# A closing GpSimd elementwise add into the hold scratch after the ordered gather, scatter and routing work

A Trainium2 kernel in raw Bass, reviewed for correctness before it was run.

## The reference

~~~python
import numpy as np
import jax
import jax.numpy as jnp
def _softmax(x, axis=-1):
    return jax.nn.softmax(x, axis=axis)
def _gelu(x):
    return jax.nn.gelu(x, approximate=True)
def _silu(x):
    return jax.nn.silu(x)
def _sigmoid(x):
    return jax.nn.sigmoid(x)
def _layernorm(x, axis=-1, eps=1e-05):
    m = jnp.mean(x, axis=axis, keepdims=True)
    v = jnp.var(x, axis=axis, keepdims=True)
    return (x - m) / jnp.sqrt(v + eps)
def _scatter_add(tgt, idx, src, axis=0):
    return tgt.at[idx].add(src)
def _segment_sum(src, seg, n):
    return jax.ops.segment_sum(src, seg, n)
kernel_name = 'mk_xattn_ffn_d1_seqx_r4_e65c50'
def setup_inputs(seed: int=0):
    np.random.seed(seed)
    _w = jnp.asarray
    def _rec_inputs():
        import jax
        import jax.numpy as jnp
        _rk = jax.random.key(seed)
        x = -0.000125 + 0.9999 * jax.random.normal(jax.random.fold_in(_rk, 1), (4, 512, 512), jnp.float32)
        _lenS = 512 - jax.random.randint(jax.random.fold_in(_rk, 7), (4,), 0, max(1, 512 // 4) + 1, jnp.int32)
        _lenS2 = 512 - jax.random.randint(jax.random.fold_in(_rk, 8), (4,), 0, max(1, 512 // 4) + 1, jnp.int32)
        fside_BxS2xS2_0 = -3.05549e-07 + 0.0199987 * jax.random.normal(jax.random.fold_in(_rk, 11), (4, 512, 512), jnp.float32)
        _ctx_1024P = jax.random.normal(jax.random.fold_in(_rk, 12), (4, 16, 256), jnp.float32)
        _ctx_1024c = jax.random.dirichlet(jax.random.fold_in(_rk, 512), 0.3 * jnp.ones((16,), jnp.float32), (4, 512))
        _ctx_1024t = jnp.einsum('bsk,bkd->bsd', _ctx_1024c, _ctx_1024P)
        _ctx_1024t = _ctx_1024t * jax.lax.rsqrt(jnp.mean(jnp.square(_ctx_1024t)) + 1e-12) * 0.953939
        ctx_1024 = 6.82029e-06 + 0.0200006 * (_ctx_1024t + 0.3 * jax.random.normal(jax.random.fold_in(_rk, 612), (4, 512, 256), jnp.float32))
        return (x, fside_BxS2xS2_0, ctx_1024)
    x, fside_BxS2xS2_0, ctx_1024 = _rec_inputs()
    def _L0_xattn_setup():
        import jax, jax.numpy as jnp
        import numpy as np
        EPS = 1e-06
        QMAX = 127.0
        def _smooth_quant_linear(x, w):
            amax_x = jnp.max(jnp.abs(x), axis=0)
            amax_w = jnp.max(jnp.abs(w), axis=0)
            s = jnp.sqrt(jnp.maximum(amax_x, EPS) / jnp.maximum(amax_w, EPS))
            s = jnp.maximum(s, EPS)
            xs = x / s
            ws = w * s
            x_scale = jnp.maximum(jnp.max(jnp.abs(xs), axis=-1, keepdims=True), EPS) / QMAX
            w_scale = jnp.maximum(jnp.max(jnp.abs(ws), axis=-1, keepdims=True), EPS) / QMAX
            x_q = jnp.clip(jnp.round(xs / x_scale), -QMAX, QMAX)
            w_q = jnp.clip(jnp.round(ws / w_scale), -QMAX, QMAX)
            return x_q @ w_q.T * x_scale * w_scale.T
        def _expert_forward(xe, guw, dw):
            h = _smooth_quant_linear(xe, guw)
            gate, up = jnp.split(h, 2, axis=-1)
            a = jax.nn.silu(gate) * up
            return _smooth_quant_linear(a, dw)
        key = jax.random.key(seed)
        k1, k2, k3 = jax.random.split(key, 3)
        E, T, D, I = (8, 512, 512, 256)
        x = jax.random.normal(k1, (E, T, D), dtype=jnp.float32)
        gate_up_weight = jax.random.normal(k2, (E, 2 * I, D), dtype=jnp.float32) * 0.02
        down_weight = jax.random.normal(k3, (E, D, I), dtype=jnp.float32) * 0.02
        return {'x': x, 'gate_up_weight': gate_up_weight, 'down_weight': down_weight}
    _L0_xattn_all = _L0_xattn_setup()
    _L0_xattn_in = {k: v for k, v in _L0_xattn_all.items() if k in ()}
    del _L0_xattn_all
    def _L0_ffn_setup():
        import jax, jax.numpy as jnp
        import numpy as np
        NUM_EXPERTS = 8
        EXPERTS_PER_TOK = 2
        key = jax.random.key(seed)
        k1, k2, k3, k4, k5 = jax.random.split(key, 5)
        B, T, D, F, E = (4, 256, 512, 256, NUM_EXPERTS)
        return {'x': jax.random.normal(k1, (B, T, D), dtype=jnp.float32), 'router_w': jax.random.normal(k2, (D, E), dtype=jnp.float32) * 0.02, 'gate_proj': jax.random.normal(k3, (E, D, F), dtype=jnp.float32) * 0.02, 'up_proj': jax.random.normal(k4, (E, D, F), dtype=jnp.float32) * 0.02, 'down_proj': jax.random.normal(k5, (E, F, D), dtype=jnp.float32) * 0.02}
    _L0_ffn_all = _L0_ffn_setup()
    _L0_ffn_in = {k: v for k, v in _L0_ffn_all.items() if k in ('router_w', 'gate_proj', 'up_proj', 'down_proj')}
    del _L0_ffn_all
    return {'x': x, 'fside_BxS2xS2_0': fside_BxS2xS2_0, 'ctx_1024': ctx_1024, 'L0_ffn_router_w': _L0_ffn_in['router_w'], 'L0_ffn_gate_proj': _L0_ffn_in['gate_proj'], 'L0_ffn_up_proj': _L0_ffn_in['up_proj'], 'L0_ffn_down_proj': _L0_ffn_in['down_proj']}
def reference(x, fside_BxS2xS2_0, ctx_1024, L0_ffn_router_w, L0_ffn_gate_proj, L0_ffn_up_proj, L0_ffn_down_proj):
    import jax
    import jax.numpy as jnp
    def _L0_xattn_ref(x, gate_up_weight, down_weight):
        import jax, jax.numpy as jnp
        import numpy as np
        EPS = 1e-06
        QMAX = 127.0
        def _smooth_quant_linear(x, w):
            amax_x = jnp.max(jnp.abs(x), axis=0)
            amax_w = jnp.max(jnp.abs(w), axis=0)
            s = jnp.sqrt(jnp.maximum(amax_x, EPS) / jnp.maximum(amax_w, EPS))
            s = jnp.maximum(s, EPS)
            xs = x / s
            ws = w * s
            x_scale = jnp.maximum(jnp.max(jnp.abs(xs), axis=-1, keepdims=True), EPS) / QMAX
            w_scale = jnp.maximum(jnp.max(jnp.abs(ws), axis=-1, keepdims=True), EPS) / QMAX
            x_q = jnp.clip(jnp.round(xs / x_scale), -QMAX, QMAX)
            w_q = jnp.clip(jnp.round(ws / w_scale), -QMAX, QMAX)
            return x_q @ w_q.T * x_scale * w_scale.T
        def _expert_forward(xe, guw, dw):
            h = _smooth_quant_linear(xe, guw)
            gate, up = jnp.split(h, 2, axis=-1)
            a = jax.nn.silu(gate) * up
            return _smooth_quant_linear(a, dw)
        return jax.vmap(_expert_forward)(x, gate_up_weight, down_weight)
    def _L0_ffn_ref(x, router_w, gate_proj, up_proj, down_proj):
        import jax, jax.numpy as jnp
        import numpy as np
        NUM_EXPERTS = 8
        EXPERTS_PER_TOK = 2
        E, K = (NUM_EXPERTS, EXPERTS_PER_TOK)
        scores = jnp.einsum('btd,de->bte', x, router_w).astype(jnp.float32)
        routing_weights, routing_idx = jax.lax.top_k(jax.nn.softmax(scores, axis=-1), K)
        routing_weights = (routing_weights / jnp.sum(routing_weights, axis=-1, keepdims=True)).astype(x.dtype)
        onehot = jax.nn.one_hot(routing_idx, E, dtype=x.dtype)
        dispatch_mask = jnp.sum(onehot, axis=2)
        combine_weights = jnp.einsum('btke,btk->bte', onehot, routing_weights)
        dispatched = x[:, :, None, :] * dispatch_mask[..., None]
        gate = jnp.einsum('bted,edf->btef', dispatched, gate_proj)
        up = jnp.einsum('bted,edf->btef', dispatched, up_proj)
        act = jax.nn.silu(gate) * up
        expert_out = jnp.einsum('btef,efd->bted', act, down_proj)
        return jnp.einsum('bted,bte->btd', expert_out, combine_weights)
    x = x + _L0_xattn_ref(_layernorm(x, axis=-1), fside_BxS2xS2_0, ctx_1024)
    x = x + _L0_ffn_ref(_layernorm(x, axis=-1), L0_ffn_router_w, L0_ffn_gate_proj, L0_ffn_up_proj, L0_ffn_down_proj)
    return x
_drawn_inputs = setup_inputs
def setup_inputs(seed=0):
    import zlib
    import numpy as np
    out = dict(_drawn_inputs(seed))
    spreads = {}
    factors = {}
    for name, (base, spread) in spreads.items():
        noise = np.random.default_rng([zlib.crc32(name.encode()), seed]).standard_normal(out[name].shape)
        drawn = base * np.exp(spread * noise) if base else spread * noise
        out[name] = jnp.asarray(drawn.astype(out[name].dtype))
    for name, factor in factors.items():
        out[name] = (out[name] * factor).astype(out[name].dtype)
    return out
~~~

## The kernel before

This version passed the check below.

Parts that the change does not touch are left out, as marked.

~~~python
from contextlib import ExitStack
from functools import partial
import concourse.bass as bass
from concourse import mybir
F32 = mybir.dt.float32
F16 = mybir.dt.float16
BF16 = mybir.dt.bfloat16
I32 = mybir.dt.int32
ALU = mybir.AluOpType
ACT = mybir.ActivationFunctionType
AX = mybir.AxisListType
P = 128
LN_EPS = 1e-5
EPS = 1e-6
QMAX = 127.0
ROUND = 12582912.0
X_SCALE = 256.0
A_SCALE = 16.0
C_SCALE = 1024.0
LEAST = 1e30
def in_order(text):
    return [(entry.rsplit(" ", 1)[0], int(entry.rsplit(" ", 1)[1])) for entry in text.split(", ")]
EARLY = 9
SP_ORDER = in_order(
# ... lines 25 to 31 left out
POOL_ORDER = in_order(
# ... lines 33 to 40 left out
DVE_ORDER = in_order(
# ... lines 42 to 53 left out
ACT_ORDER = in_order(
# ... lines 55 to 68 left out
PE_ORDER = in_order(
# ... lines 70 to 83 left out
FILLERS = {
# ... lines 85 to 88 left out
class Signals:
    def __init__(self, nc, ctx):
        self.nc, self.ctx, self.made = nc, ctx, {}
    def __call__(self, name):
        if name not in self.made:
            self.made[name] = self.ctx.enter_context(self.nc.semaphore(name))
# ... lines 95 to 122 left out
def block_kernel(nc, x, w1, w2, router_w, gate_w, up_w, down_w, out):
    B, T, D = x.shape
    O1 = w1.shape[1]
    I = w2.shape[2]
    E, _, F = gate_w.shape
    J = T // P
    C = D // P
    IC = I // P
    FC = F // P
    NT = B * J
    N = B * T
    TOPK = 2
    TILES = (N * TOPK + E * (P - 1)) // P
    K = TOPK
    SLOTS = P // E
    MOST = TILES - EARLY
    GROUPS = [(0, 1), (2,), (3,)]
    group_of = {b: g for g, members in enumerate(GROUPS) for b in members}
    PHASES = ([(0, 0, EARLY, GROUPS[0])] if EARLY else []) + [(len(GROUPS) - 1, EARLY, MOST, range(B))]
    assert O1 == T == D and 2 * I == O1 and C * F == FC * D and E * SLOTS == P and SLOTS * P >= N
    assert EARLY * P <= len(GROUPS[0]) * T * TOPK - E * (P - 1) + P - 1 and B * J == NT and (K + 1) * P <= 512
    tokens_dram = nc.dram_tensor("tokens", (N + P, D), F32).ap()
    with ExitStack() as ctx:
        def sb(name, shape, dt):
            return ctx.enter_context(nc.sbuf_tensor(name, shape, dt))
        def ps(name):
            return ctx.enter_context(nc.psum_tensor(name, [P, 2, 512], F32))
        sem = Signals(nc, ctx)
        TOKEN_ROWS = 3
# ... lines 152 to 163 left out
        scores = sb("scores", [P, NT, E], F32)
        gather_at = sb("gather_at", [P, TILES], I32)
        scatter_at = sb("scatter_at", [P, TILES], I32)
        slot_weight = sb("slot_weight", [P, TILES], F32)
        expert_at = sb("expert_at", [P, TILES], I32)
        scatter_after = sb("scatter_after", [P, TILES], I32)
        bank_t, bank_r, bank_q, bank_h = ps("bank_t"), ps("bank_r"), ps("bank_q"), ps("bank_h")
        hold_p = sb("hold_p", [P, TILES], F32)
        hold_v = sb("hold_v", [P, 1], F32)
        preference = sb("preference", [P, E], F32)
        pad_row = sb("pad_row", [P, TILES], F32)
        tile_number = sb("tile_number", [P, TILES], F32)
        expert_base = sb("expert_base", [P, E], F32)
        no_later = sb("no_later", [P, E, E], F32)
# ... lines 178 to 204 left out
        valid = sb("valid", [P, 2], F32)
        tile_onehot = sb("tile_onehot", [P, TILES], F16)
        before_e = sb("before_e", [P, E, E], F32)
        ends = sb("ends", [P, E], F32)
        left = sb("left", [P, E], F32)
        sorted_out = sb("sorted_out", [P, 5, TILES], F32)
        unused = sb("unused", [P, TILES], F32)
        row_of_slot = sb("row_of_slot", [P, TILES], F32)
        weight_sum = sb("weight_sum", [P, TILES], F32)
        def hold(pool, i):
            pool.tensor_tensor(hold_p[:, i:i + 1], identf[:, 0:1], identf[:, 0:1], ALU.add)
        def spread(ap, shape, axis):
            return ap.unsqueeze(axis).to_broadcast(shape)
        part1 = ExitStack()
        def tmp(name, shape, dt):
            return part1.enter_context(nc.sbuf_tensor(name, shape, dt))
# ... lines 221 to 249 left out
        with ExitStack() as inputs:
            x_in = inputs.enter_context(nc.sbuf_tensor("x_in", [P, J, D], F32))
# ... lines 252 to 279 left out
        pool_order = [stage for stage in pool_order if stage not in waiting] + [("gather", EARLY + n) for n in range(1, J)]
        to_scatter = waiting + [("scatter", i) for i in range(EARLY, TILES)]
        LAST = TILES - 1
        act_order.append(("x high", EARLY))
        dve_order.append(("x low", EARLY))
        for i in range(EARLY, TILES):
            if i + J < TILES:
                pool_order.append(("gather", i + J))
            for _ in range(2 if to_scatter[0] not in waiting and i % 3 == 0 else 1):
                if to_scatter and to_scatter[0][1] <= i:
                    pool_order.append(to_scatter.pop(0))
            if EARLY + 2 <= i < LAST:
                act_order.append(("take y", i - 2))
            if i + 1 < TILES:
                pe_order.append(("x low", i + 1))
                act_order.append(("x high", i + 1))
# ... lines 296 to 326 left out
        IN_STAGE = 6 if EARLY else 0
# ... lines 328 to 336 left out
        NUMBERS = 4 + B + 1 + len(PHASES) + 4 + 2
# ... lines 338 to 346 left out
        def _(sp):
# ... lines 348 to 358 left out
                else:
                    for n in range(2):
                        half = slice(n * D // 2, (n + 1) * D // 2)
                        sp.dma_start(w1_in[:, :, half], w1_dram[b][:, :, half]).then_inc(sem(f"w1_half{n}"), 16)
            def load_w2(b):
                if b > 0:
                    ring_q.done(sp, "w2 transposed", IC - 1, b - 1)
                sp.dma_start(w2_in[:, :, 0:I], w2_dram[b]).then_inc(sem("w2_in"), 16)
            def load_x_again(b):
                if b == 0:
                    sp.wait_ge(sem("pad_stored"), 16)
                else:
                    sp.wait_ge(sem(f"x1_stored{b - 1}"), 16)
                    sp.wait_ge(sem("xn2_ready"), upto(b - 1, J))
                    ring_q.done(sp, "tokens", 1, 2 * b - 1)
                sp.dma_start(x1[:], x_dram[b]).then_inc(sem("x_again"), 16)
            def load_expert(k):
                if k >= 3:
                    sp.wait_ge(sem("lo_done"), k - 2)
                sp.dma_start(staged(k), expert_dram[k % 3][k // 3]).then_inc(sem(f"stage_in{k % 3}"), 16)
            def store_x1(b):
                sp.wait_ge(sem("x1_ready"), upto(b, J))
                sp.dma_start(out_dram[b], x1[:]).then_inc(sem(f"x1_stored{b}"), 16)
            def store_tokens(b):
                sp.wait_ge(sem("xn2_ready"), upto(b, J))
                sp.dma_start(tokens_out[b], xn2[:]).then_inc(sem(f"tokens_stored{b}"), 16)
            def store_pad(_):
                sp.wait_ge(sem("zeroed"), 1)
                sp.dma_start(tokens_dram[N:N + P], blank).then_inc(sem("pad_stored"), 16)
            in_turn(sp_order, {"store pad": store_pad, "load x": load_x, "load w1": load_w1, "load w2": load_w2, "load x again": load_x_again,
                               "store x1": store_x1, "store tokens": store_tokens, "load expert": load_expert})
            sp.wait_ge(sem("router_in"), 16)
            for b in range(B):
                sp.wait_ge(sem(f"x1_stored{b}"), 16)
            if EARLY:
                sp.wait_ge(sem("added"), 16 * EARLY)
            sp.sem_inc(sem("landed"), 1)
            for i in range(EARLY, TILES):
                n = i - EARLY
                sp.wait_ge(sem(f"added{n % (2 * J)}"), 16 * (n // (2 * J) + 1))
                sp.sem_inc(sem("landed"), 1)
        @block.gpsimd
        def _(pool):
            pool.memset(identf[:], 0.0).then_inc(sem("blank"), 1)
            pool.memset(below[:], 1.0).then_inc(sem("blank"), 1)
            pool.memset(mean, 1.0 / D).then_inc(sem("mean_made"), 1)
            pool.memset(nothing[:], 0.0).then_inc(sem("nothing_made"), 1)
            pool.memset(share[:], 1.0 / P).then_inc(sem("share_made"), 1)
            pool.memset(power[:, 0], -0.5).then_inc(sem("constants"), 1)
            pool.memset(power[:, 1], 0.5).then_inc(sem("constants"), 1)
            pool.wait_ge(sem("blank"), 2)
            pool.affine_select(out=identf[:], in_=identf[:], compare_op=ALU.not_equal, fill=1.0, base=0,
                               pattern=[[-1, P]], channel_multiplier=1).then_inc(sem("constants"), 1)
            pool.affine_select(out=below[:], in_=below[:], compare_op=ALU.is_gt, fill=0.0, base=0,
                               pattern=[[1, P]], channel_multiplier=-1).then_inc(sem("constants"), 1)
            for t in (amax[0], amax[1]):
                pool.memset(t[:, :, :, :, 1], EPS).then_inc(sem("floors"), 1)
            pool.memset(rmax[:, :, :, :, :, 1], 1.0 / QMAX).then_inc(sem("floors"), 1)
            for t, n in ((xn, D), (w1_in, D), (av, I), (w2_in, I)):
                pool.memset(t[:, :, n], EPS).then_inc(sem("floors"), 1)
            pool.wait_ge(sem("constants"), 4)
            pool.memset(onesb[:], 1.0).then_inc(sem("constants"), 1)
            pool.memset(blank, 0.0).then_inc(sem("zeroed"), 1)
            def iota(t, pattern, start, step):
                pool.iota(t, pattern, base=start, channel_multiplier=step,
                          allow_small_or_imprecise_dtypes=True).then_inc(sem("numbers"), 1)
            def select(t, compare, start, pattern, step):
                pool.affine_select(out=t, in_=t, compare_op=compare, fill=0.0, base=start, pattern=pattern,
                                   channel_multiplier=step).then_inc(sem("numbers"), 1)
            iota(preference[:], [[-1, E]], E, 0)
            iota(expert_base[:], [[SLOTS * P, E]], 0, 0)
            iota(number[:], [[1, P], [0, J]], 0, 0)
            iota(partition[:], [[0, 1]], 0, 1)
            for b in range(B):
                iota(values[:, 0, b], [[0, K], [1, J]], b * T + 1, J)
            iota(pad_row[:], [[P, TILES]], N + 1, 1)
            for _, start, n, _ in PHASES:
                iota(tile_number[:, start:start + n], [[1, n]], 0, 0)
            pool.memset(no_later[:], 1.0).then_inc(sem("ones_made"), 1)
            pool.memset(owners[:], 1.0).then_inc(sem("ones_made"), 1)
            pool.wait_ge(sem("ones_made"), 2)
            select(no_later[:], ALU.is_ge, 0, [[1, E], [-1, E]], 0)
            select(owners[:, 0], ALU.is_ge, -SLOTS, [[-SLOTS, E]], 1)
            for n in (1, 2):
                select(owners[:, n], ALU.is_ge, 0, [[-SLOTS, E]], 1)
            first = 4 + B + 1 + len(PHASES) + 4
            pool.wait_ge(sem("numbers"), first)
            for n in (1, 2):
                select(owners[:, n], ALU.is_ge, SLOTS - 1, [[SLOTS, E]], -1)
            def low(k):
                hi, lo = parts(k)
                pool.wait_ge(sem("hi_done"), k + 1)
                pool.tensor_tensor(lo, staged(k), hi, ALU.subtract).then_inc(sem("lo_done"), 1)
            def deviation(which, b):
                v, r, s = mv[:, b % 2, which], rstd[:, b % 2, which], shift[:, b % 2, which]
                done = sem(f"rstd{which}")
                pool.wait_ge(sem(f"moments{which}"), upto(b, J))
                if which == 1 and b > 1:
                    pool.wait_ge(sem("gap_ready"), group_of[b - 2] + 1)
                pool.tensor_scalar(r, v[:, :, 1], LN_EPS, None, ALU.add).then_inc(done, 1)
                pool.tensor_scalar(s, v[:, :, 0], -1.0, None, ALU.mult).then_inc(done, 1)
                pool.wait_ge(done, upto(b, 3, 1))
                pool.tensor_tensor(r, r, power[:, 0, 0:J], ALU.pow).then_inc(done, 1)
                pool.wait_ge(done, upto(b, 3, 2))
                pool.tensor_tensor(s, s, r, ALU.mult).then_inc(sem(f"shift{which}"), 1)
            def root(which, b):
                q, s = ratio[which][:, b % 2], smooth[which][:, b % 2, 1]
                done = sem(f"root{which}")
                pool.wait_ge(sem(f"w_clamped{which}"), upto(b, 2))
                pool.wait_ge(sem(f"x_clamped{which}"), upto(b, 1))
                pool.tensor_tensor(q, q, clamped[which][:, b % 2, 0], ALU.mult).then_inc(done, 1)
                pool.wait_ge(done, upto(b, 3, 0))
                pool.tensor_tensor(s, q, power[:, 1, 0:chunks[which]], ALU.pow).then_inc(done, 1)
                pool.wait_ge(done, upto(b, 3, 1))
                pool.tensor_scalar(s, s, EPS, None, ALU.max).then_inc(done, 1)
            def smooth_w1(b):
                ring_w.emptied(pool, "rows 1", 0, b)
                for j in range(0, J, J // 2):
                    rows = w1_in[:, j:j + J // 2, 0:D]
                    pool.tensor_tensor(rows, rows, spread(row_s1[:], [P, J // 2, D], 1), ALU.mult).then_inc(sem("ws_ready"), 1)
            def smooth_w2(b):
                ring_w.emptied(pool, "rows 2", 0, b)
                pool.tensor_tensor(w2_in[:, :, 0:I], w2_in[:, :, 0:I], spread(row_s2[:], [P, J, I], 1), ALU.mult).then_inc(sem("ds_ready"), 1)
            def gate_times_up(b):
                if b > 0:
                    ring_q.done(pool, "a transposed", IC - 1, b - 1)
                for j in range(0, J, 2):
                    pool.wait_ge(sem("silu_done"), upto(b, J // 2, j // 2))
                    pool.tensor_tensor(av[:, j:j + 2, 0:I], h[:, j:j + 2, 0:I], h[:, j:j + 2, I:2 * I], ALU.mult).then_inc(sem("a_ready"), 1)
            def gap_of(g):
                m = len(GROUPS[g])
                first = GROUPS[g][0] % 2
                pool.wait_ge(sem("mask_ready"), g + 1)
                pool.tensor_tensor(gap[:, 0:m], best[:, 0, 0:m], best[:, 1, 0:m], ALU.subtract).then_inc(sem("gap_made"), 1)
                pool.wait_ge(sem("gap_made"), g + 1)
                pool.wait_ge(sem("shift1"), GROUPS[g][-1] + 1)
                pool.tensor_tensor(gap[:, 0:m], gap[:, 0:m], rstd[:, first:first + m, 1], ALU.mult).then_inc(sem("gap_ready"), 1)
            def residual(b):
                pool.wait_ge(sem("x_again"), 16 * upto(b, 1))
                for j in range(J):
                    ring_h.emptied(pool, "product 2", j, b)
                    pool.tensor_tensor(x1[:, j], x1[:, j], xn2[:, j], ALU.add).then_inc(sem("x1_ready"), 1)
            started = []
            def gather(i):
                phase = phase_of[i]
                if phase not in started:
                    started.append(phase)
                    pool.wait_ge(sem("pad_stored"), 16)
                    pool.wait_ge(sem("lo_done"), 3 * E)
                    for b in PHASES[phase][3]:
                        pool.wait_ge(sem(f"tokens_stored{b}"), 16)
                    pool.wait_ge(sem("gather_ready"), phase + 1)
                before = xg_before(i)
                if before is not None:
                    ring_t.done(pool, "x low", 0, before)
                rows = tokens_dram[0:T * len(GROUPS[0])] if i < EARLY else tokens_dram
                pool.indirect_dma_start(out=xg(i), out_offset=None, in_=rows,
                                        in_offset=bass.IndirectOffsetOnAxis(ap=gather_at[:, i:i + 1], axis=0)
                                        ).then_inc(sem(f"gathered{i % J}"), 16)
            def scatter(i):
                phase = phase_of[i]
                if i == PHASES[phase][1]:
                    for b in PHASES[phase][3]:
                        pool.wait_ge(sem(f"x1_stored{b}"), 16)
                    pool.wait_ge(sem("scatter_ready"), phase + 1)
                if i < EARLY:
                    if i > 0:
                        pool.wait_ge(sem("added"), 16 * i)
                    landing = sem("added")
                else:
                    before = pool.value_load(scatter_after[0:1, i:i + 1], min_val=1, max_val=MOST)
                    pool.wait_ge(sem("landed"), before)
                    hold(pool, i)
                    landing = sem(f"added{(i - EARLY) % (2 * J)}")
                ring_q.emptied(pool, "take y", 0, i)
                pool.indirect_dma_start(out=out, out_offset=bass.IndirectOffsetOnAxis(ap=scatter_at[:, i:i + 1], axis=0),
                                        in_=y(i), in_offset=None, compute_op=ALU.add).then_inc(landing, 16)
            in_turn(pool_order, {"gather": gather, "scatter": scatter, "deviation 1": partial(deviation, 0), "deviation 2": partial(deviation, 1),
                                 "root 1": partial(root, 0), "root 2": partial(root, 1), "smooth w1": smooth_w1,
                                 "smooth w2": smooth_w2, "gate times up": gate_times_up, "residual": residual, "gap": gap_of, "low": low})
        @block.vector
        def _(dve):
            dve.wait_ge(sem("floors"), 7)
            dve.wait_ge(sem("means"), 1)
            dve.tensor_tensor(rwc[:], rw[:], spread(bank_h[:, 1, 0:E], [P, C, E], 1), ALU.subtract).then_inc(sem("centred"), 1)
            def moments(which, src, b):
                st, m = stats[:, b % 2, which], mv[:, b % 2, which]
                for j in range(J):
                    if which == 0 and b == 0:
                        dve.wait_ge(sem(f"x_piece{j}"), 16)
                    elif which == 0 and j == 0:
                        dve.wait_ge(sem("x_in"), 16 * b)
                    elif which == 1:
                        dve.wait_ge(sem("x1_ready"), upto(b, J, j))
                    dve.bn_stats(st[:, j], src[:, j]).then_inc(sem(f"stats{which}"), 1)
                dve.wait_ge(sem(f"stats{which}"), upto(b, J))
                dve.tensor_copy(hold_v[:], st[:, 0, 0:1])
                if b > 1:
                    dve.wait_ge(sem(f"shift{which}"), b - 1)
                for j in range(J):
                    dve.bn_aggr(m[:, j], st[:, j]).then_inc(sem(f"moments{which}"), 1)
            def column_max(stage, which, side, b):
                n = chunks[which]
                for c in range(n):
                    bank = ring_t.empty(dve, stage, c, b)
                    dve.tensor_reduce(amax[which][:, b % 2, side, c, 0:1], bank, AX.X, ALU.max,
                                      apply_absolute_value=True).then_inc(ring_t.taken, 1)
                ring_t.emptied(dve, stage, n - 1, b)
                return dve.tensor_reduce(clamped[which][:, b % 2, side], amax[which][:, b % 2, side], AX.X, ALU.max)
            def weight_columns(stage, which, b):
                done = sem(f"w_clamped{which}")
                column_max(stage, which, 1, b).then_inc(done, 1)
                dve.wait_ge(done, upto(b, 2, 0))
                dve.reciprocal(ratio[which][:, b % 2], clamped[which][:, b % 2, 1]).then_inc(done, 1)
            def row_columns(stage, which, b):
                column_max(stage, which, 0, b).then_inc(sem(f"x_clamped{which}"), 1)
            def smoothing(which, b):
                dve.wait_ge(sem(f"root{which}"), upto(b, 3))
                dve.reciprocal(smooth[which][:, b % 2, 0], smooth[which][:, b % 2, 1]).then_inc(sem(f"smooth{which}"), 1)
            def row_scales(which, side, src, ready, cuts, b):
                done = sem(f"row_max{which}{side}")
                m, s = rmax[:, b % 2, which, side], scale[:, b % 2, which, side]
                for n in range(cuts):
                    rows = slice(n * J // cuts, (n + 1) * J // cuts)
                    dve.wait_ge(ready, upto(b, cuts, n))
                    dve.tensor_reduce(m[:, rows, 0], src[:, rows], AX.X, ALU.max, apply_absolute_value=True).then_inc(done, 1)
                dve.wait_ge(done, upto(b, cuts + 1, cuts - 1))
                dve.tensor_reduce(s, m, AX.X, ALU.mult).then_inc(done, 1)
                dve.wait_ge(done, upto(b, cuts + 1))
                dve.reciprocal(inv[:, b % 2, which, side], s).then_inc(sem(f"inv{which}{side}"), 1)
            def smooth_x(b):
                row = ring_x.empty(dve, "rows 1", 0, b)
                for j in range(0, J, J // 2):
                    rows = xn[:, j:j + J // 2, 0:D]
                    dve.tensor_tensor(rows, rows, spread(row, [P, J // 2, D], 1), ALU.mult).then_inc(sem("xs_ready"), 1)
                dve.wait_ge(sem("xs_ready"), upto(b, 2))
                dve.sem_inc(ring_x.taken, 1)
            def smooth_a(b):
                row = ring_x.empty(dve, "rows 2", 0, b)
                dve.tensor_tensor(av[:, :, 0:I], av[:, :, 0:I], spread(row[:, 0:I], [P, J, I], 1), ALU.mult).then_inc(sem("as_ready"), 1)
                dve.wait_ge(sem("as_ready"), upto(b, 1))
                dve.sem_inc(ring_x.taken, 1)
            def product1(b):
                ring_w.emptied(dve, "w1 scale row", 0, b)
                if b > 0:
                    dve.wait_ge(sem("a_ready"), upto(b - 1, J // 2))
                for j in range(J):
                    bank = ring_h.empty(dve, "product 1", j, b)
                    dve.scalar_tensor_tensor(out=h[:, j], in0=bank, scalar=scale[:, b % 2, 0, 0, j:j + 1], in1=row_w1[:],
                                             op0=ALU.mult, op1=ALU.mult).then_inc(ring_h.taken, 1)
            def product2(b):
                ring_x.emptied(dve, "w2 scale row", 0, b)
                if b > 0:
                    dve.wait_ge(sem(f"tokens_stored{b - 1}"), 16)
                for j in range(J):
                    bank = ring_h.empty(dve, "product 2", j, b)
                    dve.scalar_tensor_tensor(out=xn2[:, j], in0=bank, scalar=scale[:, b % 2, 1, 0, j:j + 1], in1=row_w2[:],
                                             op0=ALU.mult, op1=ALU.mult).then_inc(ring_h.taken, 1)
            steps = [0]
            def then(ins):
                steps[0] += 1
                ins.then_inc(sem("route"), 1)
                dve.wait_ge(sem("route"), steps[0])
            def members(g):
                return len(GROUPS[g]), slice(GROUPS[g][0] * J, (GROUPS[g][-1] + 1) * J)
            def choose(g):
                m, chunk = members(g)
                shape = [P, m, J, E]
                score = scores[:, chunk].rearrange("p (m j) e -> p m j e", j=J)
                w = work[:, 0:m]
                liked = preference[:].unsqueeze(1).unsqueeze(1).to_broadcast(shape)
                if g == 0:
                    dve.wait_ge(sem("numbers"), NUMBERS)
                    then(dve.tensor_reduce(expert_row[:], owners[:, 0], AX.X, ALU.add))
                    then(dve.tensor_copy(expert_col[:], expert_row[:]))
                    then(dve.scalar_tensor_tensor(out=slot_row[:], in0=expert_row[:], scalar=-float(SLOTS), in1=partition[:],
                                                  op0=ALU.mult, op1=ALU.add))
                for b in GROUPS[g]:
                    ring_q.emptied(dve, "scores", 0, 2 * b + 1)
                for k in range(K):
                    b, p, ch = best[:, k, 0:m], pick[:, k, 0:m], chosen[:, 0:m, k]
                    then(dve.tensor_reduce(b, score, AX.X, ALU.max))
                    then(dve.tensor_tensor(w, score, spread(b, shape, 3), ALU.is_equal))
                    then(dve.tensor_tensor(w, w, liked, ALU.mult))
                    then(dve.tensor_reduce(p, w, AX.X, ALU.max))
                    then(dve.tensor_tensor(ch, liked, spread(p, shape, 3), ALU.is_equal))
                    if k == 0:
                        then(dve.scalar_tensor_tensor(out=score, in0=ch, scalar=-LEAST, in1=score, op0=ALU.mult, op1=ALU.add))
                dve.tensor_tensor(mask[:, 0:m * J].rearrange("p (m j) e -> p m j e", j=J), chosen[:, 0:m, 0], chosen[:, 0:m, 1],
                                  ALU.add).then_inc(sem("mask_ready"), 1)
            def after_sort(step):
                g = group_of[step // K]
                if step == K * (GROUPS[g][-1] + 1) - 1:
                    ring_w.done(dve, "table", 0, g)
                else:
                    dve.wait_ge(sem("sorted"), step + 1 - g)
            def place(g):
                m, chunk = members(g)
                rank = ring_x.empty(dve, "place", 0, g)
                if g > 0:
                    ring_x.emptied(dve, "place", 0, g - 1)
                dve.tensor_copy(base[g + 1][:], rank[:, m * J * E:(m * J + 1) * E]).then_inc(sem("base_ready"), 1)
                then(dve.tensor_tensor(slots[:, 0:m], chosen[:, 0:m].rearrange("p m k j e -> p m k (j e)"),
                                       spread(rank[:, 0:m * J * E].rearrange("p (m x) -> p m x", m=m), [P, m, K, J * E], 2), ALU.mult))
                spare = rank[:, 2 * P:2 * P + 2 * m * K * J].rearrange("p (s m k j) -> p s m k j", s=2, m=m, k=K)
                pos, rounding = spare[:, 0], spare[:, 1]
                then(dve.tensor_reduce(pos, slots[:, 0:m].rearrange("p m k (j e) -> p m k j e", e=E), AX.X, ALU.add))
                then(dve.tensor_scalar(rounding, pos, 1.0 / P, 0.5 / P - 0.5, ALU.mult, ALU.add))
                then(dve.tensor_scalar(place_of[:, 1, 0:m], rounding, ROUND, ROUND, ALU.add, ALU.subtract))
                dve.scalar_tensor_tensor(out=place_of[:, 0, 0:m], in0=place_of[:, 1, 0:m], scalar=-float(P), in1=pos,
                                         op0=ALU.mult, op1=ALU.add).then_inc(ring_x.taken, 1)
                ring_x.emptied(dve, "place", 0, g)
                for n, b in enumerate(GROUPS[g]):
                    for k in range(K):
                        step = K * b + k
                        if step >= K:
                            after_sort(step - K)
                        for s in range(2):
                            then(dve.tensor_tensor(onehot[:, k, s], spread(number[:, :, 0:2], [P, J // 2, P, 2], 1),
                                                   spread(place_of[:, s, n, k].rearrange("p (h i) -> p h i", i=2), [P, J // 2, P, 2], 2),
                                                   ALU.is_equal))
                        if n == 0 and k == 0:
                            batches = slice(GROUPS[g][0], GROUPS[g][-1] + 1)
                            dve.wait_ge(sem("weighed"), g + 1)
                            then(dve.tensor_tensor(values[:, 2, batches], weight[:, 0:m], values[:, 1, batches], ALU.subtract))
                        if step > 0:
                            after_sort(step - 1)
                        for half in range(2):
                            ins = dve.tensor_tensor(packed[:, :, half], spread(onehot[:, k, 0, half], [P, 3, P, 2], 1),
                                                    spread(values[:, :, b, k, 2 * half:2 * half + 2], [P, 3, P, 2], 2), ALU.mult)
                            if half == 0:
                                then(ins)
                            else:
                                ins.then_inc(sem("packed"), 1)
            def add_to_table(g):
                bank = ring_w.empty(dve, "table", 0, g)
                part = bank[:, 0:3 * P].rearrange("p (v l) -> p v l", v=3)
                if g == 0:
                    ins = dve.tensor_copy(table[:], part)
                else:
                    ring_w.emptied(dve, "table", 0, g - 1)
                    if EARLY and g == 1:
                        ring_w.done(dve, "indices", 0, 0)
                    ins = dve.tensor_tensor(table[:], part, table[:], ALU.add)
                ins.then_inc(ring_w.taken, 1)
            def list_tiles(phase):
                group, start, n, _ = PHASES[phase]
                final = phase == len(PHASES) - 1
                sign = 1.0 if final else -1.0
                if phase > 0:
                    ring_w.done(dve, "indices", 0, phase - 1)
                ring_x.emptied(dve, "place", 0, group)
                then(dve.tensor_tensor(count[:], base[group + 1][:], expert_base[:], ALU.subtract))
                then(dve.tensor_scalar(count[:], count[:], 1.0 / P, sign * (0.5 - 0.5 / P), ALU.mult, ALU.add))
                then(dve.tensor_scalar(tiles_of[:, 2], count[:], ROUND, ROUND, ALU.add, ALU.subtract))
                if phase > 0:
                    then(dve.tensor_tensor(tiles_of[:, 0], tiles_of[:, 2], tiles_of[:, 1], ALU.subtract))
                else:
                    then(dve.tensor_copy(tiles_of[:, 0], tiles_of[:, 2]))
                    then(dve.memset(tiles_of[:, 1], 0.0))
                then(dve.tensor_tensor(owned[:], tiles_of[:], owners[:], ALU.mult))
                then(dve.tensor_reduce(owned_sum[:], owned[:], AX.X, ALU.add))
                then(dve.scalar_tensor_tensor(out=tile_at[:], in0=owned_sum[:, 0:1], scalar=slot_row[:], in1=owned_sum[:, 1:2],
                                              op0=ALU.add, op1=ALU.subtract))
                then(dve.tensor_tensor(valid[:, 0:1], slot_row[:], owned_sum[:, 2:3], ALU.is_lt))
                then(dve.scalar_tensor_tensor(out=valid[:, 1:2], in0=slot_row[:], scalar=owned_sum[:, 1:2], in1=valid[:, 0:1],
# ... lines 725 to 728 left out
            def tiles_done(phase):
                then(dve.tensor_tensor(before_e[:], spread(tiles_of[:, 0], [P, E, E], 1), no_later[:], ALU.mult))
                then(dve.tensor_reduce(ends[:], before_e[:], AX.X, ALU.add))
                then(dve.tensor_tensor(left[:], ends[:], tiles_of[:, 0], ALU.subtract))
                then(dve.tensor_scalar(left[:], left[:], -1.0, float(EARLY), ALU.mult, ALU.add))
                then(dve.scalar_tensor_tensor(out=tiles_of[:, 1], in0=left[:], scalar=0.0, in1=tiles_of[:, 0], op0=ALU.max, op1=ALU.min))
            def indices(phase):
# ... lines 736 to 740 left out
                token = sorted_out[:, 0, cols]
                then(dve.scalar_tensor_tensor(out=unused[:, cols], in0=token, scalar=0.0, in1=pad_row[:, cols], op0=ALU.is_equal,
                                              op1=ALU.mult))
                then(dve.scalar_tensor_tensor(out=row_of_slot[:, cols], in0=token, scalar=-1.0, in1=unused[:, cols], op0=ALU.add,
                                              op1=ALU.add))
                dve.tensor_scalar(gather_at[:, cols], row_of_slot[:, cols], float(N), None, ALU.min).then_inc(sem("gather_ready"), 1)
                dve.tensor_copy(expert_at[:, cols], sorted_out[:, 3, cols]).then_inc(sem("experts_known"), 1)
                then(dve.tensor_copy(scatter_at[:, cols], row_of_slot[:, cols]))
                dve.tensor_scalar(scatter_after[:, cols], sorted_out[:, 4, cols], 1.0, None,
                                  ALU.add).then_inc(sem("scatter_ready"), 1)
                then(dve.tensor_tensor(weight_sum[:, cols], sorted_out[:, 1, cols], sorted_out[:, 2, cols], ALU.add))
                dve.tensor_scalar(slot_weight[:, cols], weight_sum[:, cols], 1.0 / (C_SCALE * A_SCALE), None,
                                  ALU.mult).then_inc(sem("weights_ready"), 1)
# ... lines 754 to 1078 left out
_INS = ["x", "fside_BxS2xS2_0", "ctx_1024", "L0_ffn_router_w", "L0_ffn_gate_proj", "L0_ffn_up_proj", "L0_ffn_down_proj"]
def kernel(**inputs):
# ... lines 1081 to 1085 left out
    for name in _INS:
        a = np.ascontiguousarray(inputs[name])
        arrays[f"in_{name}"] = a
        args.append(nc.dram_tensor(f"in_{name}", a.shape, mybir.dt.from_np(a.dtype), kind="ExternalInput").ap())
    B, T, D = arrays["in_x"].shape
    E = arrays["in_L0_ffn_router_w"].shape[1]
    tiles = (B * T * 2 + E * (P - 1)) // P
    args.append(nc.dram_tensor("out", (B * T + (tiles + 1) * P, D), F32, kind="ExternalOutput").ap())
# ... lines 1094 to 1097 left out
~~~

## The change

After the Pool engine has issued its whole ordered list of gathers, scatters and helper stages, one more elementwise instruction runs on it. It adds `pad_row` to itself and puts the result in the scratch tensor `hold_p`, which no stage reads. The results of the kernel are meant to stay as they were, with the Pool stream ending on an ordinary engine instruction after its last scatter.

~~~diff
--- before.py
+++ after.py
@@ -535,8 +535,9 @@
                                         in_=y(i), in_offset=None, compute_op=ALU.add).then_inc(landing, 16)
             in_turn(pool_order, {"gather": gather, "scatter": scatter, "deviation 1": partial(deviation, 0), "deviation 2": partial(deviation, 1),
                                  "root 1": partial(root, 0), "root 2": partial(root, 1), "smooth w1": smooth_w1,
                                  "smooth w2": smooth_w2, "gate times up": gate_times_up, "residual": residual, "gap": gap_of, "low": low})
+            pool.tensor_tensor(hold_p[:, 0:TILES], pad_row[:], pad_row[:], ALU.add)
         @block.vector
         def _(dve):
             dve.wait_ge(sem("floors"), 7)
             dve.wait_ge(sem("means"), 1)
~~~

## The check

The check is the build for the chip, then a run in the instruction-level simulator with its race detector on. The run must end, and the outputs must be finite and agree with the reference within bounds. The ways it can end:

A. it passes
B. a data race: two accesses to the same memory (SBUF, PSUM or DRAM) that nothing orders, a PSUM bank conflict among them
C. a semaphore race: a wait that different increments can meet, or an increment or clear that is not ordered with a wait and can change what the wait sees
D. deadlock or hang: instructions wait on each other for ever, whether the build finds the cycle, the simulator stops, or the run times out
E. NaN or inf turns up in an output or on the way
F. wrong values: finite, but they differ from the reference by more than the check allows
G. a read of memory that was never written or still holds another tile's data, or an access out of bounds
H. the build refuses the kernel: no space, an operand or instruction that the hardware rules do not allow, or a check of the builder such as low-precision accumulation
I. the chip stops the program with an error

## The review, before the run

The change adds one instruction at the end of the Pool block: `pool.tensor_tensor(hold_p[:, 0:TILES], pad_row[:], pad_row[:], ALU.add)`. It carries no `then_inc`, and no wait stands in front of it.

**Shapes, dtypes, space.** TILES = (2048·2 + 8·127)//128 = 39. Both tensors are `[P, TILES]` F32 in SBUF, so every column is in bounds. The Pool engine already runs a two-input F32 add in `hold`. No allocation changes. Both tensors come from `sb`, which enters them in `ctx`, so they do not belong to the `part1` temporaries. Safe.

**Read of `pad_row`.** Pool writes it once with `iota(pad_row[:], [[P, TILES]], N + 1, 1)`, which increments `numbers`. `first = 4 + B + 1 + len(PHASES) + 4` = 4+4+1+2+4 = 15 equals the 15 increments issued before `pool.wait_ge(sem("numbers"), first)`. That wait therefore needs the `pad_row` increment too, so the iota has landed. In the code shown, later DVE uses only read `pad_row`. Safe, and the values are finite.

**Semaphores and progress.** Nothing is incremented or waited on, so no count shifts. The instruction comes after all gathers and scatters, so it delays no other engine's input. Deadlock and semaphore races are closed.

**Values.** No shown line reads `hold_p`, and `out` is untouched. Wrong values and NaN are very unlikely.

**Write to `hold_p`.** This is the place that deserves the least trust. `hold(pool, i)` writes `hold_p[:, i:i+1]` for every i from EARLY = 9 to 38, so 30 columns. None of those writes has a semaphore. The new instruction writes columns 0 to 38 and overlaps all 30 of them. The question is what orders the pairs.

After `hold(pool, 38)` comes `ring_q.emptied(pool, "take y", 0, i)`, a wait for another engine's work on `y`. Then comes the indirect DMA, whose increment is given by the DMA's completion. Neither is a completion signal of the hold add. `landed` is raised by SP from DMA completions, so it does not cover the hold either. With no later Pool compute instruction whose increment Pool waits for, the last hold and the new add are ordered only by issue.

On Pool and DVE the file does not rely on issue order. `deviation` waits on `done` between dependent Pool operations on the same partitions, `gap_of` waits on `gap_made`, and DVE's `then` waits after nearly every step. The Trainium skill's GPSIMD Engine Reference agrees that consecutive Pool instructions are no barrier between the cores. On silicon, the same core owns the same partitions in both writes, so the final bytes would probably be harmless. A race detector that works from happens-before edges does not judge harmlessness.

The scratch shapes point the same way. `hold_v` is `[P, 1]` and is rewritten in each `moments` call. Before each rewrite, DVE waits on `stats`, raised by `bn_stats` instructions issued after the previous `hold_v` write, so completion is established. The Pool holds have no such self-wait, and `hold_p` gives each hold its own column. That layout avoids unordered write-after-write, and the full-width write removes the protection.

A pass remains possible if the detector takes two writes from one engine as ordered by program order. No shown line has overlapping same-engine writes with no ordering path, so nothing supports that leniency. A repair would put `then_inc` on the holds and a Pool wait before the final add, or send the add to a fresh tensor.

Chances: A 27%, B 68%, C 1%, D 1%, E 0.5%, F 0.5%, G 1%, H 1%, I 0%.

Forecast: B

## The result

The version failed with a data race.

~~~text
RaceCondition: Single-core race (core 0)
WRITE(hold_p) without proper synchronization with prior op WRITE(hold_p) which is Pool instruction #194, but this WRITE is only synchronized with Pool instructions through #174.
Prior Instruction I-665 :  PL TensorTensor wait:S[landed]>=R[Pool_tmp_load_scatter_after_655] out=[dt.float32@hold_p_set+9:[[39, 128], [1, 1]]] in=[dt.float32@identf_set:[[128, 128], [1, 1]], dt.float32@identf_set:[[128, 128], [1, 1]]] op=AluOpType.add 
Current Instruction I-1181 :  PL TensorTensor out=[dt.float32@hold_p_set:[[39, 128], [1, 39]]] in=[dt.float32@pad_row_set:[[39, 128], [1, 39]], dt.float32@pad_row_set:[[39, 128], [1, 39]]] op=AluOpType.add 
~~~

## The repair

A later version passed the same check. Against the failing version:

~~~diff
--- before.py
+++ after.py
@@ -164,18 +164,19 @@
         scores = sb("scores", [P, NT, E], F32)
         gather_at = sb("gather_at", [P, TILES], I32)
         scatter_at = sb("scatter_at", [P, TILES], I32)
         slot_weight = sb("slot_weight", [P, TILES], F32)
         expert_at = sb("expert_at", [P, TILES], I32)
         scatter_after = sb("scatter_after", [P, TILES], I32)
         bank_t, bank_r, bank_q, bank_h = ps("bank_t"), ps("bank_r"), ps("bank_q"), ps("bank_h")
         hold_p = sb("hold_p", [P, TILES], F32)
         hold_v = sb("hold_v", [P, 1], F32)
+        last_p = sb("last_p", [P, 1], F32)
         preference = sb("preference", [P, E], F32)
         pad_row = sb("pad_row", [P, TILES], F32)
         tile_number = sb("tile_number", [P, TILES], F32)
         expert_base = sb("expert_base", [P, E], F32)
         no_later = sb("no_later", [P, E, E], F32)
         owners = sb("owners", [P, 3, E], F32)
         number = sb("number", [P, P, J], F16)
         values = sb("values", [P, 3, B, K, J], F16)
         partition = sb("partition", [P, 1], F32)
@@ -530,19 +531,19 @@
                     pool.wait_ge(sem("landed"), before)
                     hold(pool, i)
                     landing = sem(f"added{(i - EARLY) % (2 * J)}")
                 ring_q.emptied(pool, "take y", 0, i)
                 pool.indirect_dma_start(out=out, out_offset=bass.IndirectOffsetOnAxis(ap=scatter_at[:, i:i + 1], axis=0),
                                         in_=y(i), in_offset=None, compute_op=ALU.add).then_inc(landing, 16)
             in_turn(pool_order, {"gather": gather, "scatter": scatter, "deviation 1": partial(deviation, 0), "deviation 2": partial(deviation, 1),
                                  "root 1": partial(root, 0), "root 2": partial(root, 1), "smooth w1": smooth_w1,
                                  "smooth w2": smooth_w2, "gate times up": gate_times_up, "residual": residual, "gap": gap_of, "low": low})
-            pool.tensor_tensor(hold_p[:, 0:TILES], pad_row[:], pad_row[:], ALU.add)
+            pool.tensor_tensor(last_p[:], identf[:, 0:1], identf[:, 0:1], ALU.add)
         @block.vector
         def _(dve):
             dve.wait_ge(sem("floors"), 7)
             dve.wait_ge(sem("means"), 1)
             dve.tensor_tensor(rwc[:], rw[:], spread(bank_h[:, 1, 0:E], [P, C, E], 1), ALU.subtract).then_inc(sem("centred"), 1)
             def moments(which, src, b):
                 st, m = stats[:, b % 2, which], mv[:, b % 2, which]
                 for j in range(J):
                     if which == 0 and b == 0:
~~~

## Which parts matter

Each of these was run through the same check:

- only the part of the repair at lines 173 to 173 (from `preference = sb("preference", [P, E], F32)`) of the failing version: failed with a data race, as before

## Why

The added line is `pool.tensor_tensor(hold_p[:, 0:TILES], pad_row[:], pad_row[:], ALU.add)`. It writes columns 0 to 38 of `hold_p`, since TILES = (2048·2 + 8·127)//128 = 39. The tool prints the same width: `out=[dt.float32@hold_p_set:[[39, 128], [1, 39]]]`.

Part of that range was already written on the same engine. `scatter(i)` calls `hold(pool, i)` for every i of EARLY = 9 or more, and `hold` writes `hold_p[:, i:i + 1]`. That covers the 30 columns 9 to 38, all of which the new write covers again.

The prior instruction in the message writes `hold_p_set+9` with one element per partition. That is column 9, so i = 9, the first hold. Its `wait:S[landed]` matches `pool.wait_ge(sem("landed"), before)`, which stands directly before `hold(pool, i)`.

Nothing orders the pair. `hold` has no `then_inc`, and the new line has no wait in front of it. Pool could still learn that the hold had finished by waiting on the increment of a later Pool compute instruction.

The message says this had not happened. The hold is Pool instruction #194, and the new write is synchronized only through #174. In the code shown, the waits Pool passes after a hold are on `landed`, on DMA or other engines' work such as `ring_q.emptied(pool, "take y", 0, i)`, and on conditions for later gathers. The `landed` count is raised by SP after the scatter DMAs land, and each scatter increment belongs to its DMA, not to the hold in front of it. The detector did not accept issue order on Pool as ordering.

Before the change the holds were just as unordered among themselves. They raised no race because each hold has its own column, so no two of them overlap.

The repair adds `last_p = sb("last_p", [P, 1], F32)` and changes the final line to `pool.tensor_tensor(last_p[:], identf[:, 0:1], identf[:, 0:1], ALU.add)`. The change of destination removes the fault. No other shown line writes or reads `last_p`, so the last instruction's write has no earlier access to be ordered with. This removes the overlap itself and is a cure, not a way of quieting the check. The holds keep their missing increments, and they need none while their columns stay disjoint.

The allocation alone was run and failed as before, so neither the presence of the new tensor nor the shift in SBUF layout is enough by itself. The final line cannot be tried without the allocation it names.

The new source, `identf[:, 0:1]`, gives the operands the shape of `last_p`. Reading it is safe: Pool waits for `constants` to reach 4, and four instructions increment it before that wait, the `affine_select` on `identf` among them. Reading `pad_row` was also ordered, by the wait for `numbers` at `first` = 15. The message names only the write to `hold_p`. A final add into `last_p` from one column of `pad_row` should therefore pass too; not run.

The evidence does not settle which instruction #174 is. Nor does it show whether increments on the holds with a Pool wait before the wide write would have passed; not run.

## On a chip

Harm on a chip is unlikely: no line shown reads `hold_p`, and by the Trainium skill's GPSIMD Engine Reference each Q7 core serves its own 16 partitions and starts the next instruction once it has finished its share of the one before. Both writes to a given partition therefore fall to the same core in issue order. This rests on that page and the code; no chip run is shown.

## The review in hindsight

The review named the cause and chose the right letter. The deciding step was listing the holds as writes without a semaphore, "so 30 columns. None of those writes has a semaphore.", and then checking that neither the `y` wait nor the scatter's increment reports a hold's completion. It also saw that one column per hold is what kept the earlier version clean, and its second suggestion, a fresh tensor, is the repair that passed.

One step is narrower than the fault. It concludes that "the last hold and the new add are ordered only by issue", reasoning from `hold(pool, 38)`. The tool stopped on column 9, the first hold, with Pool synchronized only through an instruction 20 numbers before it. Checking whether any wait after the first hold is met by a later Pool compute increment would have shown that the gap begins at that hold.

## What to carry to other kernels

When an instruction is added that writes a scratch tensor, list every earlier write and read of the same bytes, those on the same engine included, and find the wait or explicit drain that proves each has completed. Issue order on Pool did not count for this race detector. An increment given to a DMA issued afterwards does not report the compute instruction before it. Scratch cut into one column per use can be safe only because the columns never overlap; a write across the full width needs a wait, an explicit drain or a tensor of its own.
